# A change to a kernel

A Trainium2 kernel in raw Bass. Each change is traced through the code before it is run; then its result is given, and at the end why.

## The inputs

From the reference program:

~~~python
kernel_name = 'mk_gnn_resnorm_d1_gnn_r32_4e9b6c'
_drawn_inputs = setup_inputs
def setup_inputs(seed: int=0):
    np.random.seed(seed)
    _w = jnp.asarray
    def _rec_inputs():
        import jax
        import jax.numpy as jnp
        _gk = jax.random.key(seed)
        x = -0.000202 + 1 * jax.random.normal(jax.random.fold_in(_gk, 1), (3125, 128), jnp.float32)
        _s = jax.random.randint(jax.random.fold_in(_gk, 2), (25000,), 0, 3125, jnp.int32)
        _d = jax.random.randint(jax.random.fold_in(_gk, 3), (25000,), 0, 3125, jnp.int32)
        _loop = jnp.arange(3125, dtype=jnp.int32)
        src = jnp.concatenate([_s, _d, _loop])
        dst = jnp.concatenate([_d, _s, _loop])
        _o = jnp.argsort(dst, stable=True)
        src = src[_o]
        dst = dst[_o]
        edge_attr_128 = -8.513e-05 + 0.999844 * jax.random.normal(jax.random.fold_in(_gk, 12), (53125, 128), jnp.float32)
        return (x, src, dst, edge_attr_128)
    x, src, dst, edge_attr_128 = _rec_inputs()
    def _L0_gnn_setup():
        import jax, jax.numpy as jnp
        import numpy as np
        N_NODES = 50000
        N_EDGES = 20000
        EMB = 128
        BN_EPS = 1e-05
        key = jax.random.key(seed)
        ks = jax.random.split(key, 8)
        node_feat = jax.random.normal(ks[0], (N_NODES, EMB), dtype=jnp.float32)
        edge_feat = jax.random.normal(ks[1], (N_EDGES, EMB), dtype=jnp.float32)
        src = jax.random.randint(ks[2], (N_EDGES,), 0, N_NODES, dtype=jnp.int64)
        dst = jax.random.randint(ks[3], (N_EDGES,), 0, N_NODES, dtype=jnp.int64)
        eps = jnp.zeros((1,), dtype=jnp.float32)
        W1 = jax.random.normal(ks[4], (EMB, 2 * EMB), dtype=jnp.float32) * (1.0 / np.sqrt(EMB))
        b1 = jnp.zeros((2 * EMB,), dtype=jnp.float32)
        gamma = jnp.ones((2 * EMB,), dtype=jnp.float32)
        beta = jnp.zeros((2 * EMB,), dtype=jnp.float32)
        W2 = jax.random.normal(ks[5], (2 * EMB, EMB), dtype=jnp.float32) * (1.0 / np.sqrt(2 * EMB))
        b2 = jnp.zeros((EMB,), dtype=jnp.float32)
        return {'node_feat': node_feat, 'edge_feat': edge_feat, 'src': src, 'dst': dst, 'eps': eps, 'W1': W1, 'b1': b1, 'gamma': gamma, 'beta': beta, 'W2': W2, 'b2': b2}
    _L0_gnn_all = _L0_gnn_setup()
    _L0_gnn_in = {k: v for k, v in _L0_gnn_all.items() if k in ('eps', 'W1', 'b1', 'gamma', 'beta', 'W2', 'b2')}
    del _L0_gnn_all
    return {'x': x, 'src': src, 'dst': dst, 'edge_attr_128': edge_attr_128, 'L0_gnn_eps': _L0_gnn_in['eps'], 'L0_gnn_W1': _L0_gnn_in['W1'], 'L0_gnn_b1': _L0_gnn_in['b1'], 'L0_gnn_gamma': _L0_gnn_in['gamma'], 'L0_gnn_beta': _L0_gnn_in['beta'], 'L0_gnn_W2': _L0_gnn_in['W2'], 'L0_gnn_b2': _L0_gnn_in['b2']}
def setup_inputs(seed=0):
    import zlib
    import numpy as np
    out = dict(_drawn_inputs(seed))
    spreads = {'L0_gnn_b1': (0.0, 0.1),
     'L0_gnn_gamma': (1.0, 0.2),
     'L0_gnn_beta': (0.0, 0.1),
     'L0_gnn_b2': (0.0, 0.1)}
    factors = {}
    for name, (base, spread) in spreads.items():
        noise = np.random.default_rng([zlib.crc32(name.encode()), seed]).standard_normal(out[name].shape)
        drawn = base * np.exp(spread * noise) if base else spread * noise
        out[name] = jnp.asarray(drawn.astype(out[name].dtype))
    for name, factor in factors.items():
        out[name] = (out[name] * factor).astype(out[name].dtype)
    return out
~~~

## The kernel

This version passes the check below. Parts that the changes do not touch are left out, as marked.

~~~python
from contextlib import ExitStack
import concourse.bass as bass
from concourse import mybir
ALU = mybir.AluOpType
ACT = mybir.ActivationFunctionType
AX_X = mybir.AxisListType.X
F32 = mybir.dt.float32
F16 = mybir.dt.float16
BF16 = mybir.dt.bfloat16
I32 = mybir.dt.int32
U32 = mybir.dt.uint32
P = 128
BANK = 512
LN_EPS = 1e-5
BN_EPS = 1e-5
ROWS = 2
GROUP = P * ROWS
WIN = 20
CHUNK = 3
STEPS_A = 12
ORDER = "CGCGCCGCGCCGCCGG"
LAG = 2
A_C = ORDER.count("C")
A_G = ORDER.count("G")
FILLS = ((4, 7), (7, 10), (10, 12))
B_C = 4
HALF = 4
RING = 4
RING_C = 3
SPARE = 72
PAD = 8192
PARTS = 3
def gnn_layer(nc, x, src, dst, edge, eps, w1, b1, gamma, beta, w2, b2, out):
    N, D = x.shape
    E = src.shape[0]
    H = w1.shape[1]
    HH = H // P
    NT = -(-N // P)
    NL = N - (NT - 1) * P
    NB = -(-N // BANK)
    Q = -(-E // (2 * GROUP))
    QW = 2 * GROUP
    QL = E - (Q - 1) * QW
    G = 2 * Q
    GL = E - (G - 1) * GROUP
    T = G * ROWS
    GC = STEPS_A * A_C
    GF = A_G
    CHUNKS = A_C // CHUNK
    STEP_W = A_C + A_G
    WA = GF
    WB = WA + STEPS_A * STEP_W
    GB = GC + GF + STEPS_A * A_G
    TILES = [-(-NT // (hi - lo)) for lo, hi in FILLS]
    NT_C = max(n * (hi - lo) for n, (lo, hi) in zip(TILES, FILLS))
    STARTS = [0] + [2 * ((lo * A_C * GROUP * N // E - SPARE // 2) // 2) for lo, hi in FILLS]
    CNT = 2 * -(-(-(-(GC - 1) * GROUP * N // E) + SPARE // 2 + WIN) // 2)
    SIZES = [hi - lo for lo, hi in zip(STARTS, STARTS[1:] + [CNT])]
    EARLY = list(range(STARTS[-1] // BANK))
    PLAIN = list(range(-(-CNT // BANK), NB - 1))
    BLOCKS = EARLY + PLAIN + list(range(len(EARLY), PLAIN[0])) + [NB - 1]
    LAST = 3
    KEYS = NT * WIN
    HJ = 2 * ROWS
    assert D == P and H == HH * P and GL > 0 and Q <= P and 4 * Q <= BANK and QW - QL <= GL
    assert A_G < G - GB < 2 * HALF + 2 and KEYS <= BANK and max(SIZES) <= BANK and NT == 4 * (NB - 1) + 1
    assert A_C == CHUNKS * CHUNK and A_C % RING_C == 0 and STEP_W % RING == 0 and HALF < A_G and RING_C < RING
    assert max(TILES) <= STEP_W and FILLS[-1][1] == STEPS_A and NT <= B_C * (G - GB - LAST) + 1
    place_c = [p for p in range(STEP_W) if ORDER[p] == "C"]
    place_g = [p for p in range(STEP_W) if ORDER[p] == "G"]
    def halves(n):
        return (0, HALF), (HALF, n)
    def width(b):
        return min(BANK, N - b * BANK)
    def rows_of(t):
        return NL if t == NT - 1 else P
    x_main = x[0:(NT - 1) * P, :].rearrange("(t p) d -> p t d", p=P)
    out_v = out[0:(NT - 1) * P, :].rearrange("(t p) d -> p t d", p=P)
    with ExitStack() as ctx:
        def sb(name, shape, dt=F32):
            return ctx.enter_context(nc.sbuf_tensor(name, shape, dt))
        def sem(name):
            return ctx.enter_context(nc.semaphore(name))
        big = sb("big", [P, NT_C * CNT // 2])
        at = [0]
        def part(n):
            v = big[:, at[0]:at[0] + n]
            at[0] += n
            assert at[0] <= NT_C * CNT // 2
            return v
        cnt = big[:, :].bitcast(F16).rearrange("p (t n) -> p t n", t=NT_C)
        cnt32 = big[:, :].rearrange("p (t n) -> p t n", t=NT_C)
        hT = part(HH * N).rearrange("p (h n) -> p h n", h=HH)
        oN = part(NT * D).rearrange("p (t d) -> p t d", d=D)
        hit_all = part(NB * BANK).rearrange("p (b n) -> p b n", b=NB)
# ... lines 96 to 100 left out
        T_SET = -(-at[0] // (CNT // 2))
        at[0] = 0
        xN = sb("xN", [P, NT, D])
        xp = sb("xp", [P, NT_C, PARTS, D], BF16)
        aggT = sb("aggT", [P, N + WIN])
        w1_sb = sb("w1_sb", [P, H])
# ... lines 107 to 109 left out
        ones = sb("ones", [P, P])
        zeros = sb("zeros", [P, P])
        diff = sb("diff", [P, P])
        ident = sb("ident", [P, P])
# ... lines 114 to 127 left out
        TESTS = 8 + len(FILLS)
# ... lines 129 to 143 left out
        hit_f = sb("hit_f", [P, A_G, ROWS, WIN])
# ... lines 145 to 162 left out
        ps = ctx.enter_context(nc.psum_tensor("ps", [P, 8, BANK], F32))
        SUMS = RING
# ... lines 165 to 197 left out
        s_hg = sem("s_hg")
# ... lines 199 to 203 left out
        s_ca = sem("s_ca")
        s_agg = sem("s_agg")
        s_blk = sem("s_blk")
        s_ba = sem("s_ba")
# ... lines 208 to 241 left out
        def load_firsts(eng, name, i):
            regs = [eng.alloc_register(f"{name}{n}") for n in range(STEP_W)]
            eng.load(regs, firsts_a[0:1, bass.ds(i * STEP_W, STEP_W)])
            return [nc.snap(r, donate=True, min_val=0, max_val=CNT - WIN if ORDER[(n - LAG) % STEP_W] == "C" else N - 1)
                    for n, r in enumerate(regs)]
        def upper(v):
            return v.bitcast(BF16).rearrange("p (c two) -> p c two", two=2)[:, :, 1]
# ... lines 249 to 256 left out
        def _(sp):
# ... lines 258 to 263 left out
            def chunk(c, a):
                sp.dma_start(ebuf[:, a, :, :], edge_g[:, bass.ds(c * CHUNK, CHUNK), :]).then_inc(s_edge[a], 16)
            def slot(g, k):
                sp.dma_start(egat[:, k, :], edge_g[:, bass.ds(g, 1), :].rearrange("p a c -> p (a c)")
                             ).then_inc(s_eg[k], 16)
# ... lines 269 to 275 left out
                def group(g):
                    sp.dma_start(ebuf[:, 0, 0, :], edge_g[:, g, :]).then_inc(s_ge, 16)
# ... lines 278 to 289 left out
            with sp.Else():
# ... lines 291 to 294 left out
                with sp.Fori(1, STEPS_A) as i:
                    for w in range(STEP_W):
                        if ORDER[w] == "G":
                            k = place_g.index(w)
                            sp.wait_ge(s_win, i * STEP_W + (WA - STEP_W + w + 1))
                            slot(i * A_G + (g0 + k), k)
                        elif place_c.index(w) % CHUNK == CHUNK - 1:
                            a = place_c.index(w) // CHUNK
                            sp.wait_ge(s_win, i * STEP_W + (WA - STEP_W + w + 1))
                            chunk(i * CHUNKS + a, a)
                sp.wait_ge(s_win, WB - STEP_W + place_c[CHUNK - 1] + 1)
                chunk(STEPS_A * CHUNKS, 0)
                for n in range(G - 1 - GB):
                    k = n % A_G
                    sp.wait_ge(s_win, WB - STEP_W + place_g[k] + 1 if n == k else WB + k + 1)
                    slot(GB + n, k)
                k = (G - 1 - GB) % A_G
                sp.wait_ge(s_win, WB + k + 1)
                sp.dma_start(egat[tail_r:tail_r + 1, k, 0:D], tail_1).then_inc(s_tail, 16)
                sp.dma_start(egat[0:tail_r, k, :], tail_v).then_inc(s_tail, 16)
# ... lines 315 to 325 left out
        def _(pool):
            nc.gpsimd.memset(xN[:, NT - 1, :], 0.0).then_inc(s_xz, 1)
            nc.gpsimd.iota(diff[:, :], [[1, P]], base=0, channel_multiplier=-1,
                           allow_small_or_imprecise_dtypes=True).then_inc(s_cst, 1)
            nc.gpsimd.memset(ones[:, :], 1.0).then_inc(s_cst, 1)
            nc.gpsimd.iota(iota_w[:, :, :], [[0, HALF * ROWS], [1, WIN]], base=0, channel_multiplier=0,
                           allow_small_or_imprecise_dtypes=True).then_inc(s_cst, 1)
            nc.gpsimd.iota(iota_k[:, :], [[1, KEYS]], base=0, channel_multiplier=0,
                           allow_small_or_imprecise_dtypes=True).then_inc(s_cst, 1)
            nc.gpsimd.iota(iota_b[:, :], [[1, BANK]], base=0, channel_multiplier=0,
                           allow_small_or_imprecise_dtypes=True).then_inc(s_cst, 1)
            pool.wait_ge(s_flag, 1)
            flag = pool.value_load(wide[0:1, 0:1], min_val=0, max_val=1)
            src_c = srci[:, :, :].rearrange("p q k -> p (q k)")
            def gather(to, ix, op=ALU.bypass):
                pool.sem_inc(s_go, 1)
                return nc.gpsimd.indirect_dma_start(to, None, x[:, :], bass.IndirectOffsetOnAxis(ap=ix, axis=0),
                                                    compute_op=op)
            with pool.If(flag != 0):
                with pool.Fori(0, G) as g:
                    pool.wait_ge(s_gm, g * 2)
                    nc.gpsimd.tensor_copy(idx[:, 0, 0:ROWS], src_c[:, bass.ds(g * ROWS, ROWS)]).then_inc(s_gx, 1)
                    pool.wait_ge(s_gx, g + 1)
                    for j in range(ROWS):
                        gather(grow[:, j, :], idx[:, 0, j:j + 1]).then_inc(s_gg, 16)
                    pool.wait_ge(s_gg, g * 32 + 32)
            with pool.Else():
                def stage(g, a, n, count):
                    nc.gpsimd.tensor_copy(idx[:, a, 0:n * ROWS], src_c[:, bass.ds(g * ROWS, n * ROWS)]).then_inc(s_ix, 1)
                    pool.wait_ge(s_ix, count)
                def rows(a, k, loaded):
                    pool.wait_ge(s_eg[k], loaded)
                    for j in range(ROWS):
                        n = (k - a * HALF) * ROWS + j
                        gather(egat[:, k, j * D:(j + 1) * D], idx[:, a, n:n + 1], ALU.add).then_inc(s_gat[k], 16)
                def landed(k, done):
                    pool.wait_ge(s_gat[k], done * 16 * ROWS)
                for a, (k0, k1) in enumerate(halves(GF)):
                    stage(GC + k0, a, k1 - k0, a + 1)
# ... lines 365 to 388 left out
        def _(act):
# ... lines 390 to 396 left out
            for k, v in enumerate((b1, gamma, beta)):
                act.dma_start(col[:, k, :], v.rearrange("(h p) -> p h", p=P),
                              allow_slow_non_contiguous=True).then_inc(s_w, 16)
            act.wait_ge(s_cst, 2)
            nc.scalar.activation(warm[0:1, 0:1], ones[0:1, 0:1], ACT.Sqrt).then_inc(s_r0, 1)
# ... lines 402 to 405 left out
            act.wait_ge(s_x, 32)
            nc.scalar.activation(xp[:, 0:NT, 0, :], hi_x, ACT.Copy).then_inc(s_xp, 1)
            act.wait_ge(s_e1, 2)
            for b in range(NB):
# ... lines 410 to 412 left out
            act.wait_ge(s_xr, 1)
            nc.scalar.activation(xp[:, 0:NT, 1, :], hi_r, ACT.Copy).then_inc(s_xp, 1)
            act.wait_ge(s_flag, 1)
            flag = act.value_load(wide[0:1, 0:1], min_val=0, max_val=1)
            with act.If(flag == 0):
                def places(c, r, made):
                    for j in range(ROWS):
                        if j == 0:
                            act.wait_ge(s_hl, made)
                        last = nc.scalar.activation(far[:, j, :], iota_k[:, 0:P], ACT.Abs,
                                                    bias=nlo_c[:, bass.ds(c * ROWS + j, 1)])
                    last.then_inc(s_far, 1)
                    act.wait_ge(s_far, made)
                    nc.scalar.activation(hit_l[:, r, :, :], far[:, :, :], ACT.Relu, bias=ones[:, 0:1],
                                         scale=-1.0).then_inc(s_hl, 1)
                def store(i, m, first):
                    act.wait_ge(s_cw, i * A_C + (m + 1 + RING_C))
                    act.wait_ge(s_cc, i * A_C + (m + 1))
                    nc.scalar.activation(cnt[:, 0:NT, bass.ds(first + 1, WIN - 1)],
                                         ps[:, m % RING_C, 0:KEYS].rearrange("p (t n) -> p t n", n=WIN)[:, :, 1:WIN],
                                         ACT.Copy).then_inc(s_cc, 1)
                nlo_c = nlo[:, :, :].rearrange("p q k -> p (q k)")
                act.wait_ge(s_rel, 5)
                for c in range(RING_C - 1):
                    places(c, c, c + 1)
                act.wait_ge(s_fa, STEP_W)
                with act.Fori(0, STEPS_A) as i:
                    firsts = load_firsts(act, "first_act", i)
                    for m in range(A_C):
                        if m >= 1:
                            store(i, m - 1, firsts[place_c[m - 1] + LAG])
                        act.wait_ge(s_cw, i * A_C + (m + RING_C))
                        places(i * A_C + (m + RING_C - 1), (m + RING_C - 1) % RING_C, i * A_C + (m + RING_C))
                    store(i, A_C - 1, firsts[place_c[A_C - 1] + LAG])
            act.wait_ge(s_xp, PARTS)
            for n in range(NB * HH):
                b, h = BLOCKS[n // HH], n % HH
# ... lines 450 to 474 left out
        def _(pe):
            pe.wait_ge(s_cst, 2)
            pe.wait_ge(s_endd, 4)
            nc.tensor.matmul(ps[:, 2, 0:4 * Q], ones[0:Q, :], endd[:, :, :].rearrange("q k r -> q (k r)"),
                             start=True, stop=True).then_inc(s_bc, 1)
            pe.wait_ge(s_id, 1)
            for n, (a, need, count) in enumerate(((srcf, s_src, 1), (dstm, s_q, 2), (keyf, s_q, 3), (lof, s_qs, 3))):
                pe.wait_ge(need, count)
                v = a.rearrange("q (h p j) -> q h j p", h=2, j=ROWS)
                for k in range(HJ):
                    last = nc.tensor.transpose(ps[:, 3 + n, k * Q:(k + 1) * Q], v[:, k // ROWS, k % ROWS, :],
                                               ident[0:Q, 0:Q])
                last.then_inc(s_turn, 1)
            pe.wait_ge(s_w, 112)
            nc.tensor.matmul(ps[:, 7, 0:D + 1], ones[0:1, :], row[0:1, :], start=True, stop=True).then_inc(s_b2e, 1)
            pe.wait_ge(s_x, 32)
            for b in range(NB):
                if b >= 2:
                    pe.wait_ge(s_xs, b - 1)
                for t in range(4 * b, min(4 * b + 4, NT)):
                    r = rows_of(t)
                    k = (t - 4 * b) * P
                    last = nc.tensor.transpose(ps[:, b % 2, k:k + r], xN[0:r, t, :], ident[0:r, 0:r])
                last.then_inc(s_xt, 1)
            pe.wait_ge(s_flag, 1)
            flag = pe.value_load(wide[0:1, 0:1], min_val=0, max_val=1)
# ... lines 501 to 503 left out
            def hidden(n0, n1):
                for n in range(n0, n1):
                    b, h = BLOCKS[n // HH], n % HH
                    pe.wait_ge(s_agg, n // HH + 1)
                    if n >= RING_C:
                        pe.wait_ge(s_hd, n - RING_C + 1)
                    nc.tensor.matmul(ps[:, n % RING_C, 0:width(b)], w1_sb[:, h * P:(h + 1) * P],
                                     aggT[:, b * BANK:b * BANK + width(b)], start=True, stop=True).then_inc(s_h, 1)
            FIRST_H = len(EARLY) * HH
            with pe.If(flag != 0):
                pe.wait_ge(s_cst, 5)
                for b in range(NB):
                    last = nc.tensor.matmul(ps[:, b, :], zeros[:, :], iota_b[:, :], start=True, stop=False,
                                            skip_group_check=True)
                last.then_inc(s_gp, 1)
                with pe.Fori(0, G) as g:
                    for j in range(ROWS):
                        pe.wait_ge(s_gh, g * ROWS + j + 1)
                        for b in range(NB):
                            last = nc.tensor.matmul(ps[:, b, :], msg[:, j, :], hit_all[:, b, :], start=False,
                                                    stop=False, skip_group_check=True)
                        last.then_inc(s_gp, 1)
                for b in range(NB):
                    last = nc.tensor.matmul(ps[:, b, :], zeros[:, :], iota_b[:, :], start=False, stop=True,
                                            skip_group_check=True)
                last.then_inc(s_gp, 1)
                pe.wait_ge(s_agg, NB)
                hidden(0, FIRST_H)
            with pe.Else():
                def edge_parts(v, rows_e, rest, last_part, h, start, stop):
                    for n, e in enumerate((upper(rows_e), upper(rest), last_part)):
                        last = nc.tensor.matmul(v, e, h, start=(start and n == 0), stop=(stop and n == 2))
                    return last
                def gathered(w, bank, k, landed):
                    pe.wait_ge(s_acc, w + 1)
                    pe.wait_ge(s_gat[k], landed)
                    for j in range(ROWS):
                        last = nc.tensor.matmul(ps[:, SUMS + bank, 0:WIN], egat[:, k, j * D:(j + 1) * D],
                                                hit_f[:, k, j, :], start=(j == 0), stop=(j == ROWS - 1))
                    last.then_inc(s_win, 1)
                def multiply(t, f):
                    for n in range(PARTS):
                        nc.tensor.matmul(ps[:, RING_C, 0:SIZES[f]],
                                         xp[:, bass.ds(t, 1), n, :].rearrange("p a d -> p (a d)"),
                                         cnt[:, bass.ds(t, 1), STARTS[f]:STARTS[f] + SIZES[f]].rearrange("p a n -> p (a n)"),
                                         start=False, stop=False, skip_group_check=True)
                def bracket(f, start):
                    return nc.tensor.matmul(ps[:, RING_C, 0:SIZES[f]], zeros[:, :].bitcast(BF16)[:, 0:P],
                                            cnt[:, 0, 0:SIZES[f]], start=start, stop=not start,
                                            skip_group_check=True)
                for k in range(GF):
                    if k % HALF == 0:
                        pe.wait_ge(s_hg, k // HALF + 1)
                    gathered(k, k % RING, k, 16 * ROWS)
                def step_a(i, f=None):
                    for w in range(STEP_W):
                        n = i * STEP_W + (WA + w)
                        bank = (WA + w) % RING
                        if f is not None and w < TILES[f]:
                            multiply(i * TILES[f] + (w - FILLS[f][0] * TILES[f]), f)
                        if ORDER[w] == "G":
                            k = place_g.index(w)
                            if k % HALF == 0:
                                pe.wait_ge(s_hg, i * 2 + (k // HALF + 3))
                            gathered(n, bank, k, i * (16 * ROWS) + 2 * 16 * ROWS)
                            continue
                        m = place_c.index(w)
                        a = m // CHUNK
                        if m % CHUNK == 0:
                            pe.wait_ge(s_hc, i * CHUNKS + (a + 1))
                            pe.wait_ge(s_ec, i * CHUNKS + (a + 1))
                            pe.wait_ge(s_edge[a], i * 16 + 16)
                        pe.wait_ge(s_acc, n + 1)
                        for j in range(ROWS):
                            d = slice(j * D, (j + 1) * D)
                            parts = (upper(ebuf[:, a, m % CHUNK, d]), upper(erest[:, a, m % CHUNK, d]),
                                     elast[:, a, m % CHUNK, d])
                            for q, e in enumerate(parts):
                                last = nc.tensor.matmul(ps[:, SUMS + bank, 0:WIN], e, hit[:, a, (m % CHUNK) * ROWS + j, :],
                                                        start=(j == 0 and q == 0),
                                                        stop=(j == ROWS - 1 and q == PARTS - 1))
                        last.then_inc(s_win, 1)
                        pe.wait_ge(s_hk, i * A_C + (m + 1))
                        pe.wait_ge(s_hl, i * A_C + (m + 2))
                        pe.wait_ge(s_ca, i * A_C + (m + 1))
                        for j in range(ROWS):
                            last = nc.tensor.matmul(ps[:, m % RING_C, 0:KEYS], hit_l[:, m % RING_C, j, :],
                                                    hit_k[:, m % RING_C, j, :], start=(j == 0), stop=(j == ROWS - 1))
                        last.then_inc(s_cw, 1)
                with pe.Fori(0, FILLS[0][0]) as i:
                    step_a(i)
                pe.wait_ge(s_cz, 4)
                pe.wait_ge(s_xp, PARTS)
                for f, (lo, hi) in enumerate(FILLS):
                    pe.wait_ge(s_ca, lo * A_C + RING_C)
                    if f:
                        pe.wait_ge(s_ba, f)
                    bracket(f, True)
                    with pe.Fori(lo, hi) as i:
                        step_a(i, f)
                    bracket(f, False).then_inc(s_blk, 1)
                pe.wait_ge(s_ca, GC + RING_C)
                pe.wait_ge(s_ba, len(FILLS))
                bracket(len(FILLS), True)
                for n in range(G - GB):
                    w = WB + n
                    k = n % A_G
                    for t in range(min(n * B_C, NT), min((n + 1) * B_C, NT)):
                        multiply(t, len(FILLS))
                        if t == NT - 1:
                            bracket(len(FILLS), False).then_inc(s_blk, 1)
                    if n == G - GB - 1:
                        hidden(0, FIRST_H)
                    if k in (0, HALF):
                        pe.wait_ge(s_hg, 2 * STEPS_A + 3 + k // HALF + 2 * (n // A_G))
                    gathered(w, w % RING, k, (2 + STEPS_A + n // A_G) * 16 * ROWS)
            hidden(FIRST_H, NB * HH)
            pe.wait_ge(s_xb, 1)
            for b in range(NB):
                t0, t1 = 4 * b, min(4 * b + 4, NT)
                r = rows_of(t1 - 1)
                if b == 4:
                    pe.wait_ge(s_hd, NB * HH)
                nc.tensor.matmul(ps[0:r, (b + 4) % 8, 0:(t1 - t0) * D], ident[0:r, 0:r],
                                 xN[0:r, t0:t1, :].rearrange("p t d -> p (t d)"), start=True, stop=False,
                                 skip_group_check=True)
            for b in range(NB):
                pe.wait_ge(s_ra, b + 1)
                pe.wait_ge(s_rv, b + 1)
                for t in range(4 * b, min(4 * b + 4, NT)):
                    r = rows_of(t)
                    k = (t - 4 * b) * P
                    for h in range(HH):
                        last = nc.tensor.matmul(ps[0:r, (b + 4) % 8, k:k + D], hT[:, h, t * P:t * P + r], w2_sb[:, h, :],
                                                start=False, stop=(h == HH - 1), skip_group_check=True)
                last.then_inc(s_y, 1)
        @block.vector
        def _(dve):
            nc.vector.memset(srcq[:, :], -1).then_inc(s_pad, 1)
            nc.vector.memset(zeros[:, :], 0.0).then_inc(s_gz, 1)
            dve.wait_ge(s_cst, 1)
            nc.vector.tensor_scalar(ident[:, :], diff[:, :], 0.0, None, ALU.is_equal).then_inc(s_id, 1)
            nc.vector.memset(rel[:, T:T + 2 * HALF], -1.0).then_inc(s_rel, 1)
            nc.vector.memset(epsc[:, 0:1], BN_EPS).then_inc(s_id, 1)
# ... lines 648 to 651 left out
            nc.vector.memset(cnt32[:, NT:NT_C, :], 0.0).then_inc(s_cz, 1)
            nc.vector.memset(xp[:, NT:NT_C, :, :], 0.0).then_inc(s_cz, 1)
            dve.wait_ge(s_idx, 48)
            nc.vector.tensor_copy(dstf, dstq[:, :]).then_inc(s_q, 1)
            dve.wait_ge(s_q, 1)
            dv = dstf.rearrange("q (h c) -> q h c", h=2)
            nc.vector.tensor_reduce(ends[:, 0:2], dv, AX_X, ALU.min).then_inc(s_end, 1)
            nc.vector.tensor_reduce(ends[:, 2:4], dv, AX_X, ALU.max).then_inc(s_end, 1)
            dve.wait_ge(s_end, 2)
            dve.wait_ge(s_id, 4)
# ... lines 662 to 673 left out
            dve.wait_ge(s_low, 5)
            nc.vector.tensor_reduce(most[:, 0:1], gaps[:, 0, :], AX_X, ALU.max).then_inc(s_low, 1)
            nc.vector.tensor_reduce(most[:, 1:2], gaps[:, 0, :], AX_X, ALU.min).then_inc(s_low, 1)
            nc.vector.tensor_reduce(most[:, 2:3], gaps[:, 1, 0:G - 1], AX_X, ALU.min).then_inc(s_low, 1)
            nc.vector.tensor_reduce(most[:, 3:4], gaps[:, 2, 0:G - 1], AX_X, ALU.max).then_inc(s_low, 1)
            dve.wait_ge(s_low, 9)
            end_c = low[:, GC - 1:GC]
            for k, (v, edge_v, op) in enumerate(((most[:, 0:1], WIN, ALU.is_ge), (most[:, 1:2], 1, ALU.is_lt),
# ... lines 682 to 685 left out
                    (low[:, G - LAST:G - LAST + 1], (NB - 1) * BANK, ALU.is_lt),)):
                nc.vector.tensor_scalar(bad[:, k:k + 1], v, float(edge_v), None, op).then_inc(s_bad, 1)
            dve.wait_ge(s_bad, TESTS)
            nc.vector.tensor_reduce(bad[:, TESTS:TESTS + 1], bad[:, 0:TESTS], AX_X, ALU.max).then_inc(s_bad, 1)
            dve.wait_ge(s_bad, TESTS + 1)
            nc.vector.tensor_copy(wide[:, :], bad[:, TESTS:TESTS + 1]).then_inc(s_bad, 1)
# ... lines 692 to 698 left out
            nc.vector.scalar_tensor_tensor(out=dstm, in0=dstm, scalar=float(-PAD), in1=dstf,
                                           op0=ALU.mult, op1=ALU.add).then_inc(s_q, 1)
            nc.vector.tensor_scalar(hiq, srcq[:, :], 7, None, ALU.arith_shift_right).then_inc(s_qs, 1)
            nc.vector.tensor_scalar(loq, srcq[:, :], P - 1, None, ALU.bitwise_and).then_inc(s_qs, 1)
            dve.wait_ge(s_qs, 2)
            dve.wait_ge(s_q, 2)
# ... lines 705 to 725 left out
            dve.wait_ge(s_e1, 1)
            nc.vector.tensor_scalar(b2e[:, D:D + 1], b2e[:, D:D + 1], 1.0, None, ALU.add).then_inc(s_e1, 1)
            dve.wait_ge(s_x, 32)
            nc.vector.tensor_tensor(xr, xN[:, :, :], hi_x, ALU.subtract).then_inc(s_xr, 1)
            dve.wait_ge(s_xr, 1)
            nc.vector.tensor_tensor(xp[:, 0:NT, 2, :], xr, hi_r, ALU.subtract).then_inc(s_xp, 1)
            dve.wait_ge(s_xs, NB)
            dve.wait_ge(s_rel, 5)
            dve.wait_ge(s_cst, 5)
            flag = dve.value_load(wide[0:1, 0:1], min_val=0, max_val=1)
            with dve.If(flag != 0):
                dc = dcol[:, :, :].rearrange("p q k -> p (q k)")
                with dve.Fori(0, G) as g:
                    dve.wait_ge(s_ge, g * 16 + 16)
                    dve.wait_ge(s_gg, g * 32 + 32)
                    for j in range(ROWS):
# ... lines 742 to 747 left out
                        dve.wait_ge(s_gm, g * ROWS + (j + 1))
                        last.then_inc(s_gh, 1)
                dve.wait_ge(s_gp, G * ROWS + 2)
                for b in range(NB):
                    v = aggT[:, b * BANK:b * BANK + width(b)]
                    nc.vector.tensor_tensor(v, v, ps[:, b, 0:width(b)], ALU.add).then_inc(s_agg, 1)
            with dve.Else():
                def hits(g, to, n):
                    r = rel[:, bass.ds(g * ROWS, n * ROWS)]
                    return nc.vector.tensor_tensor(to, iota_w[:, 0:n * ROWS, :],
                                                   r.unsqueeze(2).to_broadcast([P, n * ROWS, WIN]), ALU.is_equal)
                def hits_c(c, a):
                    hits(c * CHUNK, hit[:, a, :, :], CHUNK).then_inc(s_hc, 1)
                def hits_g(g, half, n):
                    k0, k1 = halves(n)[half]
                    hits(g + k0, hit_f[:, k0:k1, :, :].rearrange("p k j n -> p (k j) n"), k1 - k0).then_inc(s_hg, 1)
                def hits_k(c, r):
                    for j in range(ROWS):
                        last = nc.vector.tensor_scalar(hit_k[:, r, j, :], iota_k[:, :], key[:, bass.ds(c * ROWS + j, 1)],
                                                       None, ALU.is_equal)
                    last.then_inc(s_hk, 1)
                def flat(v):
                    return v.rearrange("p k d -> p (k d)")
                def rest_c(a, landed):
                    dve.wait_ge(s_edge[a], landed)
                    e = flat(ebuf[:, a, :, :])
                    nc.vector.tensor_tensor(flat(erest[:, a, :, :]), e, upper(e), ALU.subtract).then_inc(s_er, 1)
                def last_c(a, made):
                    e = flat(erest[:, a, :, :])
                    dve.wait_ge(s_er, made)
                    nc.vector.tensor_tensor(flat(elast[:, a, :, :]), e, upper(e), ALU.subtract).then_inc(s_ec, 1)
                def add_to(first, w, bank):
                    dve.wait_ge(s_win, w + 1)
                    dve.wait_ge(s_acc, w + RING)
                    v = aggT[:, bass.ds(first, WIN)]
                    nc.vector.tensor_tensor(v, v, ps[:, SUMS + bank, 0:WIN], ALU.add).then_inc(s_acc, 1)
                def add_window(w, bank, g):
                    add_to(dve.value_load(lowi[0:1, bass.ds(g, 1)], min_val=0, max_val=N - 1), w, bank)
                def add_first(c, r, first):
                    dve.wait_ge(s_cc, c + 2)
                    v = cnt[:, 0:NT, bass.ds(first, 1)]
                    nc.vector.tensor_tensor(v, v, ps[:, r, 0:KEYS].rearrange("p (t n) -> p t n", n=WIN)[:, :, 0:1],
                                            ALU.add).then_inc(s_ca, 1)
                g0 = GC + GF
                nc.vector.memset(tick[:, 1:2], 0.0).then_inc(s_acc, RING)
                for half in range(2):
                    hits_g(GC, half, GF)
                rows_a = firsts_a[:, :].rearrange("p (i w) -> p i w", w=STEP_W)
                for w in range(STEP_W):
                    if ORDER[w] == "C":
                        m = place_c.index(w)
                        to, of = rows_a[:, 0:STEPS_A, w + LAG], lowi[0:1, 0:GC].rearrange("p (i m) -> p i m", m=A_C)[:, :, m]
                    elif w < STEP_W - LAG:
                        k = place_g.index(w)
                        to, of = rows_a[:, 0:STEPS_A, w + LAG], lowi[0:1, g0:GB].rearrange("p (i k) -> p i k", k=A_G)[:, :, k]
                    else:
                        k = place_g.index(w)
                        to = rows_a[:, :, w + LAG - STEP_W]
                        of = lowi[0:1, GC:GB].rearrange("p (i k) -> p i k", k=A_G)[:, :, k]
                    nc.vector.tensor_copy(to, of).then_inc(s_fa, 1)
                for k in range(HALF):
                    add_window(k, k % RING, GC + k)
                rest_c(0, 16)
                hits_c(0, 0)
                last_c(0, 1)
                hits_g(g0, 0, A_G)
                dve.wait_ge(s_fa, STEP_W)
                nc.vector.memset(tick[:, 3:4], 0.0).then_inc(s_cc, 1)
                nc.vector.memset(tick[:, 0:1], 0.0).then_inc(s_hl, 1)
                for c in range(2):
                    hits_k(c, c)
                dve.wait_ge(s_xp, PARTS)
                nc.vector.memset(cnt32[:, 0:T_SET, 0:1], 0.0).then_inc(s_ca, RING_C)
                nc.vector.memset(cnt32[:, 0:T_SET, (CNT - SPARE) // 2:CNT // 2], 0.0).then_inc(s_cw, RING_C)
                for k in range(HALF, GF - LAG):
                    add_window(k, k % RING, GC + k)
                def add_block(f, done):
                    dve.wait_ge(s_blk, f + 1)
                    dve.wait_ge(s_acc, done)
                    v = aggT[:, STARTS[f]:STARTS[f] + SIZES[f]]
                    nc.vector.tensor_tensor(v, v, ps[:, RING_C, 0:SIZES[f]], ALU.add).then_inc(s_ba, 1)
                def step_a(i, name):
                    firsts = load_firsts(dve, name, i)
                    for w in range(STEP_W):
                        if ORDER[w] == "C":
                            m = place_c.index(w)
                            dve.wait_ge(s_cw, i * A_C + (m + RING_C))
                            hits_k(i * A_C + (m + 2), (m + 2) % RING_C)
                        add_to(firsts[w], i * STEP_W + (WA + w - LAG), (WA + w - LAG) % RING)
                        if w == LAG:
                            hits_g(i * A_G + g0, 1, A_G)
                        if ORDER[w] == "G":
                            k = place_g.index(w)
                            if k == HALF:
                                hits_g(i * A_G + (g0 + A_G), 0, A_G)
                            if w >= STEP_W - LAG:
                                m = A_C + w - STEP_W
                                add_first(i * A_C + m, m % RING_C, firsts[place_c[m] + LAG])
                            continue
                        if m >= LAG:
                            add_first(i * A_C + (m - LAG), (m - LAG) % RING_C, firsts[place_c[m - LAG] + LAG])
                        a = m // CHUNK + 1
                        c = i * CHUNKS + a
                        if m % CHUNK == 0:
                            rest_c(a % CHUNKS, i * 16 + 16 * (1 + a // CHUNKS))
                        if m % CHUNK == 1:
                            last_c(a % CHUNKS, c + 1)
                            hits_c(c, a % CHUNKS)
                steps = [0] + [hi for lo, hi in FILLS]
                for f in range(len(FILLS)):
                    with dve.Fori(steps[f], steps[f + 1]) as i:
                        step_a(i, f"first_dve{f}")
                    add_block(f, steps[f + 1] * STEP_W + WA - LAG + RING)
                hits_g(GB, 1, A_G)
                dve.wait_ge(s_ba, len(FILLS))
                nc.vector.memset(tick[:, 3:4], 0.0).then_inc(s_agg, len(EARLY))
                for w in range(WB - LAG, G):
                    g = GB + w - WB
                    if w == G - LAST:
                        dve.wait_ge(s_acc, w + RING)
                        nc.vector.memset(tick[:, 2:3], 0.0).then_inc(s_agg, len(PLAIN))
                    if w == G - 1:
                        add_block(len(FILLS), w + RING)
                        dve.wait_ge(s_ba, len(FILLS) + 1)
                        nc.vector.memset(tick[:, 0:1], 0.0).then_inc(s_agg, NB - 1 - len(EARLY) - len(PLAIN))
                    add_window(w, w % RING, g)
                    if w == WB + G - GB - A_G - 1:
                        hits(GB + A_G, hit_f[:, 0:G - GB - A_G, :, :].rearrange("p k j n -> p (k j) n"),
                             G - GB - A_G).then_inc(s_hg, 1)
                dve.wait_ge(s_acc, G + RING)
                nc.vector.memset(tick[:, 1:2], 0.0).then_inc(s_agg, 1)
            for n in range(NB * HH):
                b, h = BLOCKS[n // HH], n % HH
                dve.wait_ge(s_hd, n + 1)
                nc.vector.bn_stats(bst[:, h, b, :], hT[:, h, b * BANK:b * BANK + width(b)]).then_inc(s_bst, 1)
            dve.wait_ge(s_bst, NB * HH)
            for h in range(HH):
                nc.vector.bn_aggr(bag[:, h, :], bst[:, h, :, :].rearrange("p b s -> p (b s)")).then_inc(s_bn, 1)
            dve.wait_ge(s_sd, 1)
            nc.vector.reciprocal(rsd[:, :], sd[:, :]).then_inc(s_sc, 1)
            dve.wait_ge(s_sc, 1)
            nc.vector.tensor_tensor(scl[:, :], rsd[:, :], col[:, 1, :], ALU.mult).then_inc(s_sc, 1)
            dve.wait_ge(s_sc, 2)
            nc.vector.tensor_tensor(ms[:, :], bag[:, :, 0], scl[:, :], ALU.mult).then_inc(s_sc, 1)
            dve.wait_ge(s_sc, 3)
            nc.vector.tensor_tensor(sft[:, :], col[:, 2, :], ms[:, :], ALU.subtract).then_inc(s_sc, 1)
            dve.wait_ge(s_sc, 4)
            for b in range(NB):
# ... lines 896 to 900 left out
                dve.wait_ge(s_rt, b + 1)
                nc.vector.tensor_scalar(hb, r, 0.0, None, ALU.max).then_inc(s_rv, 1)
            for b in range(NB + 1):
                if b < NB:
                    t0, t1 = 4 * b, min(4 * b + 4, NT)
                    r = rows_of(t1 - 1)
                    dve.wait_ge(s_y, b + 1)
# ... lines 908 to 921 left out
_INS = ["x", "src", "dst", "edge_attr_128", "L0_gnn_eps", "L0_gnn_W1", "L0_gnn_b1", "L0_gnn_gamma",
        "L0_gnn_beta", "L0_gnn_W2", "L0_gnn_b2"]
def kernel(**inputs):
# ... lines 925 to 930 left out
    for name in _INS:
        a = _np.ascontiguousarray(inputs[name])
        arrays[f"in_{name}_dram"] = a
        args.append(nc.dram_tensor(f"in_{name}_dram", a.shape, _mybir.dt.from_np(a.dtype), kind="ExternalInput").ap())
    out = nc.dram_tensor("out_0_dram", tuple(inputs["x"].shape), _mybir.dt.float32, kind="ExternalOutput").ap()
# ... lines 936 to 939 left out
~~~

## The check

Each version is built for the chip and then run in the instruction-level simulator with its race detector on. The run must end, and the outputs must be finite and agree with the reference within bounds. A version can fail by a data race, a semaphore race, a deadlock, NaN or inf, wrong values, a read of memory that it has not written, or a refusal by the build. The simulator fills memory that was never written with NaN and refuses most reads of bytes that still belong to an earlier tile. The race detector takes semaphore waits and drains, with what follows from them, as order. Queue order serves between TensorE's matmuls and transposes, except in the row-tile case below; on another engine it does not order a compute instruction's write after an earlier compute instruction's read, whatever the distance. It also counts as data races, when nothing orders them, two engines on one PSUM bank and 32-partition quadrant, reads included; two matmuls from different row tiles of one tiling mode into one bank and quadrant; and two Pool instructions in which different Q7 cores both read or both write the same 16 partitions, the cores being counted from each operand's start partition. A wait on an engine's compute instruction covers its earlier compute instructions. Most reads of SBUF or PSUM bytes last written under another tensor's name are refused, padding included.

## Change 1, to the kernel above

~~~diff
--- before.py
+++ after.py
@@ -65,7 +65,7 @@
     assert D == P and H == HH * P and GL > 0 and Q <= P and 4 * Q <= BANK and QW - QL <= GL
     assert A_G < G - GB < 2 * HALF + 2 and KEYS <= BANK and max(SIZES) <= BANK and NT == 4 * (NB - 1) + 1
     assert A_C == CHUNKS * CHUNK and A_C % RING_C == 0 and STEP_W % RING == 0 and HALF < A_G and RING_C < RING
-    assert max(TILES) <= STEP_W and FILLS[-1][1] == STEPS_A and NT <= B_C * (G - GB - LAST) + 1
+    assert max(TILES) <= STEP_W and FILLS[-1][1] == STEPS_A and NT <= B_C * (G - GB - 1)
     place_c = [p for p in range(STEP_W) if ORDER[p] == "C"]
     place_g = [p for p in range(STEP_W) if ORDER[p] == "G"]
     def halves(n):
@@ -541,26 +541,32 @@
                         last = nc.tensor.matmul(ps[:, SUMS + bank, 0:WIN], egat[:, k, j * D:(j + 1) * D],
                                                 hit_f[:, k, j, :], start=(j == 0), stop=(j == ROWS - 1))
                     last.then_inc(s_win, 1)
-                def multiply(t, f):
+                def multiply(t, f, first=False, done=False):
                     for n in range(PARTS):
-                        nc.tensor.matmul(ps[:, RING_C, 0:SIZES[f]],
-                                         xp[:, bass.ds(t, 1), n, :].rearrange("p a d -> p (a d)"),
-                                         cnt[:, bass.ds(t, 1), STARTS[f]:STARTS[f] + SIZES[f]].rearrange("p a n -> p (a n)"),
-                                         start=False, stop=False, skip_group_check=True)
-                def bracket(f, start):
-                    return nc.tensor.matmul(ps[:, RING_C, 0:SIZES[f]], zeros[:, :].bitcast(BF16)[:, 0:P],
-                                            cnt[:, 0, 0:SIZES[f]], start=start, stop=not start,
-                                            skip_group_check=True)
+                        last = nc.tensor.matmul(ps[:, RING_C, 0:SIZES[f]],
+                                                xp[:, bass.ds(t, 1), n, :].rearrange("p a d -> p (a d)"),
+                                                cnt[:, bass.ds(t, 1), STARTS[f]:STARTS[f] + SIZES[f]
+                                                    ].rearrange("p a n -> p (a n)"),
+                                                start=(first and n == 0), stop=(done and n == PARTS - 1),
+                                                skip_group_check=True)
+                    if done:
+                        last.then_inc(s_blk, 1)
                 for k in range(GF):
                     if k % HALF == 0:
                         pe.wait_ge(s_hg, k // HALF + 1)
                     gathered(k, k % RING, k, 16 * ROWS)
-                def step_a(i, f=None):
+                def step_a(i, f=None, first=False):
                     for w in range(STEP_W):
                         n = i * STEP_W + (WA + w)
                         bank = (WA + w) % RING
-                        if f is not None and w < TILES[f]:
-                            multiply(i * TILES[f] + (w - FILLS[f][0] * TILES[f]), f)
+                        t = -1 if f is None else w - STEP_W + TILES[f] if first else w
+                        if first and t == 0:
+                            pe.wait_ge(s_ca, i * A_C + RING_C)
+                            if f:
+                                pe.wait_ge(s_ba, f)
+                        if f is not None and 0 <= t < TILES[f]:
+                            multiply(i * TILES[f] + (t - FILLS[f][0] * TILES[f]), f, first and t == 0,
+                                     t == TILES[f] - 1)
                         if ORDER[w] == "G":
                             k = place_g.index(w)
                             if k % HALF == 0:
@@ -595,23 +601,18 @@
                 pe.wait_ge(s_cz, 4)
                 pe.wait_ge(s_xp, PARTS)
                 for f, (lo, hi) in enumerate(FILLS):
-                    pe.wait_ge(s_ca, lo * A_C + RING_C)
-                    if f:
-                        pe.wait_ge(s_ba, f)
-                    bracket(f, True)
-                    with pe.Fori(lo, hi) as i:
+                    step_a(lo, f, True)
+                    with pe.Fori(lo + 1, hi) as i:
                         step_a(i, f)
-                    bracket(f, False).then_inc(s_blk, 1)
-                pe.wait_ge(s_ca, GC + RING_C)
-                pe.wait_ge(s_ba, len(FILLS))
-                bracket(len(FILLS), True)
                 for n in range(G - GB):
                     w = WB + n
                     k = n % A_G
-                    for t in range(min(n * B_C, NT), min((n + 1) * B_C, NT)):
-                        multiply(t, len(FILLS))
-                        if t == NT - 1:
-                            bracket(len(FILLS), False).then_inc(s_blk, 1)
+                    if n == 1:
+                        pe.wait_ge(s_ca, GC + RING_C)
+                        pe.wait_ge(s_ba, len(FILLS))
+                    if n > 0:
+                        for t in range(min((n - 1) * B_C, NT), min(n * B_C, NT)):
+                            multiply(t, len(FILLS), t == 0, t == NT - 1)
                     if n == G - GB - 1:
                         hidden(0, FIRST_H)
                     if k in (0, HALF):
@@ -822,7 +823,7 @@
                 for k in range(HALF, GF - LAG):
                     add_window(k, k % RING, GC + k)
                 def add_block(f, done):
-                    dve.wait_ge(s_blk, f + 1)
+                    dve.wait_ge(s_blk, sum(hi - lo for lo, hi in FILLS[:f + 1]) + f // len(FILLS))
                     dve.wait_ge(s_acc, done)
                     v = aggT[:, STARTS[f]:STARTS[f] + SIZES[f]]
                     nc.vector.tensor_tensor(v, v, ps[:, RING_C, 0:SIZES[f]], ALU.add).then_inc(s_ba, 1)
~~~

### Trace

1. The diff, hunk by hunk.
- The assert now bounds `NT` by `B_C * (G - GB - 1)`.
- `multiply` gains `first` and `done`. It opens the group on bank 3 (`RING_C`) itself, stops it, and raises `s_blk`. `bracket` is removed.
- `step_a` on TensorE gains `first`, which shifts its tiles to the end of the step. The waits on `s_ca` and `s_ba` move to t == 0.
- The fill loop runs step `lo` unrolled, then `Fori(lo + 1, hi)`.
- The tail starts its multiplies at n == 1.
- `add_block` on VectorE waits for a new `s_blk` total.

2. Numbers. N=3125, E=53125, so NT=25, NB=7, Q=104, G=208. `ORDER` has C at 0,2,4,5,7,9,10,12,13, so A_C=9, A_G=7, STEP_W=16. GC=108, GF=7, WA=7, WB=199, GB=199, G-GB=9. TILES = [9, 9, 13] and NT_C=27. The new assert reads 25 <= 4*8 = 32, which holds.

3. Is every tile multiplied once? Fill 0 has lo=4, hi=7. The first step uses t = w-7, so w=7..15 gives t=0..8, and `i * TILES[f] + (t - FILLS[f][0] * TILES[f])` gives tiles 0..8. Steps 5 and 6 give 9..17 and 18..26 at w=0..8. Fill 1 has the same shape. Fill 2 (10, 12) uses t = w-3: w=3..15 gives tiles 0..12, and `Fori(11, 12)` gives 13..25. Tiles 25 and 26 are zeroed by the two `s_cz` memsets on `cnt32[:, NT:NT_C, :]` and `xp[:, NT:NT_C, :, :]`, and `pe.wait_ge(s_cz, 4)` still precedes the fills. Coverage is complete, with `i` a plain integer in the unrolled step, which `bass.ds` already takes in the tail.

4. Accumulation in bank 3. The opener is now `start=(first and n == 0)` with t == 0, over columns 0:SIZES[f] and all 128 output partitions. The Trainium skill's PSUM page says such a matmul clears the written bits of its bank and quadrants, overwrites, and sets the bits of its columns. All later matmuls of the fill cover exactly those columns, so they add. The removed zero matmul contributed nothing to the sum.

5. Does a repeated `stop` break the sum? `done` is true at t == TILES[f]-1 on each step, so fill 0 stops three times and continues with start=False. The PSUM page states that `last_mm` has no observable effect and that bits stay set until the next `first_mm`. The group bookkeeping is bypassed by `skip_group_check=True` on each of these matmuls. The sum survives the intermediate stops.

6. `s_blk` counts. Increments per fill are 3, 3, 2, then 1 from the tail at t == 24. The waits are f=0: 3; f=1: 6; f=2: 8; f=3: `FILLS[:4]` sums to 8 plus 3//3 = 9. They match. Could VectorE pass early on a fill's intermediate increment? For f=0 value 3 comes only from step 6 at w=8, after tiles 18..26; values 1 and 2 are below. The fourth increment needs fill 1's first multiplies, which sit behind `pe.wait_ge(s_ba, f)`, so it cannot precede `add_block(0)`'s read. The increment rides on the last matmul itself, and matmuls complete in program order, so the sums have landed when the wait passes.

7. Bank 3 between TensorE and VectorE. Fill 1 opens at w=7 of step 7 behind `s_ba` >= 1; fill 2 at w=3 of step 10 behind `s_ba` >= 2; the tail at n=1 behind `s_ba` >= 3. Each of these is raised by the `tensor_tensor` that reads the bank. Work issued before the opener uses banks 0..2 (`m % RING_C`) and 4..7 (`SUMS + bank`), not bank 3. The early transpose into `ps[:, 3, ...]` precedes the same `s_ca` wait as before the change. No collision is found.

8. cnt reads against writers. ACT `store` and VectorE `add_first` write `cnt`. The opener waits `s_ca` >= lo*9+3, meaning every add_first of groups below lo*9 is done, and each of those waited on `s_cc` for its store. That is the old value, only later in the step. Do groups of step lo, now partly written before the first multiply, touch columns STARTS[f]..STARTS[f+1]? Old multiplies already ran through steps lo..hi-1 beside those writers, and the last one still sits at w = TILES-1 of step hi-1, so no new pair of column ranges arises. The window tests that choose this branch are partly left out: kernel; the diff does not alter them.

9. Does moving the waits create a cycle? At step lo, w=7, TensorE needs add_first of group lo*9-1, issued by VectorE in step lo-1 at w=15. That needs window (lo-1)*16+20, which is TensorE's w=13 of step lo-1, already issued, and the ACT store, which needs `s_cw` from the same step. `s_ba` needs `add_block(f-1)`, whose `s_blk` increment belongs to step lo-1, w=8, and whose `s_acc` target hi*16+9 counts only windows already issued. TensorE's windows before the opener need `s_hk`: m=2 at w=4 needs VectorE's step lo, w=0, reached after `add_block`, and that is already free to run. No cycle.

10. Tail. At n=0 only `gathered` of window 199 runs. At n=1, `s_ca` >= 111 is 3 + 108 and `s_ba` >= 3 follows `add_block(2)`, whose `s_acc` target 201 is 4 plus windows 0..196; TensorE has issued through 199. Tiles run 0..3 at n=1 up to 20..23 at n=6, and at n=7 min(24,25)..25 is tile 24 with start False, stop and `s_blk`. At n=8 the range is empty.

11. Does VectorE need that sum sooner? `add_block(len(FILLS), ...)` stands at w == G-1 = 207, and its s_blk comes at n=7, before TensorE's `gathered` of 206. Its `s_acc` 211 counts windows through 206, all issued before n=8. `LAST` releases only PLAIN blocks, beyond CNT, at w=205, so a multiply one group later does not matter there.

12. `hT` overlays `cnt` in `big`. `hidden(0, FIRST_H)` is at n=8, after the last multiply on the same queue, and its `s_h` covers those earlier reads before ACT's dependent work. The `s_ca` wait at n=1 also still precedes `hidden`'s writes to banks 0..2. That order holds.

13. Operands are the old ones with different flags, so legality is unchanged. The riskiest new access is the `add_block` read of bank 3 under per-step `s_blk` increments; the totals 3, 6, 8, 9 together with `pe.wait_ge(s_ba, f)` close it. A residual doubt is start=False after a stop in the simulator, answered by `skip_group_check=True` on each of these matmuls. The forecast is that the version passes.

Verdict before the run: it passes the check (chance of passing: 88 in 100).

### Result

The version failed with a data race.

~~~text
RaceCondition: Single-core race (core 0)
WRITE(hit_f) without proper synchronization with prior op READ(hit_f) which is PE instruction #1326, but this WRITE is only synchronized with PE instructions through #1325.
Prior Instruction I-3095 :  PE Matmult wait:S[s_gat5]>=416 out=[dt.float32@ps_set+2560:[[4096, 128], [1, 20]]] in=[dt.float32@hit_f_set+200:[[280, 128], [1, 20]], dt.float32@egat_set+1280:[[1792, 128], [1, 128]]] start_tensor_calc=True stop_tensor_calc=False tile_size=(128, 128) tile_position=(0, 0) 
Current Instruction I-5002 : DVE TensorTensor out=[dt.float32@hit_f_set+160:[[280, 128], [1, 120]]] in=[dt.float32@iota_w_set:[[160, 128], [1, 120]], dt.float32@rel_set+406:[[424, 128], [1, 6], [0, 20]]] op=AluOpType.is_equal  update:S[s_hg]++1
~~~

## Trying a fix

The write is `hits_g(GB, 1, A_G)`: start 160 is slot 4 and `rel` start 406 is group 203. The prior read, with start 200 and `s_gat5` >= 416, is slot 5's in step 11, window 197; slot 6 follows in window 198. VectorE has then waited only for windows through 196, by `s_acc` >= 201 in `add_block(2)`. The old `s_blk` rode on the closing bracket, after window 198. With `done`, the eighth increment rides on tile 25 at w=12, before the slots at w=14 and w=15. The repair must order both reads before the rewrite. Waiting for `s_win` >= `WB` (199) there does that and keeps the early block release. The in-loop upper-half rewrite follows `add_to` on its step's first window, and the final `hits` follows window 200, so neither has the slip.

~~~diff
--- before.py
+++ after.py
@@ -860,4 +860,5 @@
                         step_a(i, f"first_dve{f}")
                     add_block(f, steps[f + 1] * STEP_W + WA - LAG + RING)
+                dve.wait_ge(s_win, WB)
                 hits_g(GB, 1, A_G)
                 dve.wait_ge(s_ba, len(FILLS))
~~~

`s_win` reaches 199 only after window 198's last matmul, so slots 4 to 6 have been read. Windows 197 and 198 need `s_acc` 198 and 199, and 201 stands already, so the wait closes no cycle; the original version waited as late through `s_blk`. The remaining risk is another ordering that the bracket supplied, in a left-out line or at a fill's boundary. The printed uses show none, and the block and window columns look disjoint. Chance of passing: 90 in 100.

The patched version passed the check.

The pass confirms that `hit_f` was the one fault the check still saw; the patched version was not run on a chip. The patch cures it. `s_acc` >= 201 is VectorE's own count: window 196 was waited for by `s_win` in `add_to`. The new wait also holds `add_window` of 197 and the first `s_agg` release behind window 198. Wait and rewrite could stand after that release.

## Why change 1 failed

The rule is the check's: a VectorE write must be ordered after TensorE's earlier reads of the same bytes by semaphore waits or drains, with what follows from them. Before the change the `s_blk` increment of fill 2's closing bracket, waited for in `add_block(2)`, covered these.

A chip could be harmed. The engines run independently, the Trainium skill's architecture page calls unsynchronised access to shared memory a real hazard, and TensorE may still wait for its gather while the mask is replaced.

The trace in hindsight. No step visited `hit_f`. Step 6 asked only whether `s_blk` covers the sums: "The increment rides on the last matmul itself, and matmuls complete in program order, so the sums have landed". That is true of bank 3, but it left open what else the wait in `add_block` guarded. Step 1 listed `bracket` as removed, and no later step listed what its trailing increment had ordered.

The printed code showed it: `hits_g(GB, 1, A_G)` directly follows `add_block`, and two of its three slots, 5 and 6, are read in the last step after the final multiply.

Steps 9 and 10 already held the lag: VectorE at w=15 takes the window of w=13, and the target 201 counts windows 0..196 while TensorE goes on to later ones. Both facts were used only against a cycle. Step 13 therefore named a closed access as the riskiest and wrongly forecast a pass. The counts 3, 6, 8, 9 and the accumulation argument agree with the code.

To carry over. When a semaphore increment moves to an earlier instruction, list what the waiting engine reads and writes after its wait. Check, buffer by buffer, that every conflicting access between the new and the old position is ordered before it in another way, by a wait, a drain or what follows from them.
